# A change to a kernel

A Trainium2 kernel in Tile. Each change is traced through the code before it is run; then its result is given, and at the end why.

## The inputs

From the reference program:

~~~python
kernel_name = 'mk_sandwich_d1_jaxref_r4_72d827'
_drawn_inputs = setup_inputs
def setup_inputs(seed: int=0):
    np.random.seed(seed)
    _w = jnp.asarray
    def _L0_attn_setup():
        import jax, jax.numpy as jnp
        import numpy as np
        D_MODEL = 256
        NUM_HEADS = 16
        D_H = D_MODEL // NUM_HEADS
        BATCH, SEQ = (4, 512)
        key = jax.random.key(seed)
        kx, kq, kk, kv, ko = jax.random.split(key, 5)
        sigma = (2.0 / (D_MODEL + D_MODEL)) ** 0.5
        def trunc(k):
            return jax.random.truncated_normal(k, -3.0, 3.0, (D_MODEL, D_MODEL), dtype=jnp.float32) * sigma
        return {'x': jax.random.normal(kx, (BATCH, SEQ, D_MODEL), dtype=jnp.float32), 'Wq': trunc(kq), 'Wk': trunc(kk), 'Wv': trunc(kv), 'Wo': trunc(ko)}
    _L0_attn_in = _L0_attn_setup()
    def _L0_ffn_setup():
        import jax, jax.numpy as jnp
        import numpy as np
        ALPHA = 1.702
        LIMIT = 7.0
        TOP_K = 2
        key = jax.random.key(seed)
        ks = jax.random.split(key, 4)
        B, S, H, E, I = (2, 256, 256, 8, 512)
        return {'hidden_states': jax.random.normal(ks[0], (B, S, H), jnp.float32), 'router_weight': jax.random.normal(ks[1], (E, H), jnp.float32), 'router_bias': jnp.zeros((E,), jnp.float32), 'gate_up_proj': jax.random.normal(ks[2], (E, H, 2 * I), jnp.float32) * 0.02, 'gate_up_bias': jnp.zeros((E, 2 * I), jnp.float32), 'down_proj': jax.random.normal(ks[3], (E, I, H), jnp.float32) * 0.02, 'down_bias': jnp.zeros((E, H), jnp.float32)}
    _L0_ffn_in = _L0_ffn_setup()
    _d = {'L0_attn_x': _L0_attn_in['x'], 'L0_attn_Wq': _L0_attn_in['Wq'], 'L0_attn_Wk': _L0_attn_in['Wk'], 'L0_attn_Wv': _L0_attn_in['Wv'], 'L0_attn_Wo': _L0_attn_in['Wo'], 'L0_ffn_router_weight': _L0_ffn_in['router_weight'], 'L0_ffn_router_bias': _L0_ffn_in['router_bias'], 'L0_ffn_gate_up_proj': _L0_ffn_in['gate_up_proj'], 'L0_ffn_gate_up_bias': _L0_ffn_in['gate_up_bias'], 'L0_ffn_down_proj': _L0_ffn_in['down_proj'], 'L0_ffn_down_bias': _L0_ffn_in['down_bias']}
    _x0 = _d['L0_attn_x']
    _d['L0_attn_x'] = jax.random.normal(jax.random.fold_in(jax.random.key(seed), 1), (8, 1024, 256), dtype=_x0.dtype)
    del _x0
    return _d
def setup_inputs(seed=0):
    import zlib
    import numpy as np
    out = dict(_drawn_inputs(seed))
    spreads = {'L0_ffn_router_bias': (0.0, 0.486),
     'L0_ffn_gate_up_bias': (0.0, 0.1),
     'L0_ffn_down_bias': (0.0, 0.1)}
    factors = {}
    for name, (base, spread) in spreads.items():
        noise = np.random.default_rng([zlib.crc32(name.encode()), seed]).standard_normal(out[name].shape)
        drawn = base * np.exp(spread * noise) if base else spread * noise
        out[name] = jnp.asarray(drawn.astype(out[name].dtype))
    for name, factor in factors.items():
        out[name] = (out[name] * factor).astype(out[name].dtype)
    return out
~~~

## The kernel

This version passes the check below. Parts that the changes do not touch are left out, as marked.

~~~python
import itertools
from collections import deque
from contextlib import ExitStack
import concourse.bass as bass
import concourse.tile as tile
from concourse import mybir
from concourse.bass import ds, ts
from concourse.masks import make_identity
from concourse._compat import with_exitstack
F32 = mybir.dt.float32
AF = mybir.ActivationFunctionType
ALU = mybir.AluOpType
AX = mybir.AxisListType
PSUM = bass.MemoryType.PSUM
P = 128
EPS = 1e-5
NEG = -3.0e38
ALPHA = 1.702
LIMIT = 7.0
def lockstep(*gens):
    live = list(gens)
    while live:
        for g in list(live):
            if next(g, "end") == "end":
                live.remove(g)
# ... lines 26 to 41 left out
):
    nc = tc.nc
    B, S, D = x.shape
    H = 16
    DH = D // H
    HS = 32
    HG = P // HS
    NG = H // HG
    VS = DH + 1
    KT = D // P
    NB = S // P
    QC = 512
    NC = S // QC
    E = router_w.shape[0]
    FF = down.shape[1]
    FT = FF // P
    TB = 512
    NT = B * S // TB
    NTB = TB // P
    I32 = mybir.dt.int32
    TOPK = 2
    TS = 256
    TN = TS // P
    R = B * S + TS
    ROWS = E * R + TS
    NTILES = (B * S * TOPK - E) // TS + E
    const = ctx.enter_context(tc.tile_pool(name="const", bufs=1))
    small = ctx.enter_context(tc.tile_pool(name="small", bufs=4))
    dram = ctx.enter_context(tc.tile_pool(name="dram", bufs=1, space=bass.MemoryType.DRAM))
    x1_dram = [
        dram.tile([P, NTB, D], F32, tag=f"x1d{t}", name=f"x1d{t}") for t in range(NT)
    ]
    xs_dram = dram.tile([ROWS, D], F32, name="xsd")
    ys_dram = dram.tile([NTILES * TS, D], F32, name="ysd")
    bias_dram = dram.tile([E, P, 2 * FT + D], F32, name="biasd")
    x_t = x.rearrange("b (t n p) d -> (b t) p n d", p=P, n=NTB)
    out_t = out.rearrange("b (t n p) d -> (b t) p n d", p=P, n=NTB)
    ident = const.tile([P, P], F32, name="ident")
    make_identity(nc, ident)
    nhalf = const.tile([P, NTB], F32, name="nhalf")
    nc.gpsimd.memset(nhalf, -0.5)
    cmask = const.tile([P, QC], F32, name="cmask")
# ... lines 84 to 88 left out
    lower = const.tile([P, NTB, E, E], F32, name="lower")
# ... lines 90 to 94 left out
    upper = const.tile([P, NTB, E, E], F32, name="upper")
# ... lines 96 to 100 left out
    before = const.tile([P, P], F32, name="before")
# ... lines 102 to 106 left out
    ones = const.tile([P, P], F32, name="ones")
    nc.gpsimd.memset(ones, 1.0)
    region = const.tile([P, NTB, E], F32, name="region")
# ... lines 110 to 113 left out
    zeros = const.tile([P, TN, D], F32, name="zeros")
    nc.gpsimd.memset(zeros, 0.0)
    wT = {
        name: const.tile([P, KT, D], F32, name=f"w{name}T") for name in ("q", "k", "v", "o")
    }
    rwT = const.tile([P, KT, E], F32, name="rwT")
    rbias = const.tile([P, NTB, E], F32, name="rbias")
    slots = const.tile([P, NT, TOPK, NTB], I32, name="slots")
    is_r = const.tile([P, NT, TOPK, NTB, E], F32, name="is_r")
    chosen_w = const.tile([P, NT, TOPK, NTB], F32, name="chosen_w")
    count = const.tile([P, E], F32, name="count")
    nc.gpsimd.memset(count, 0.0)
    attn = ExitStack()
    xp = attn.enter_context(tc.tile_pool(name="xload", bufs=2))
    def load_x(b):
        xt = xp.tile([P, NB, D], F32, tag="x", name=f"x_{b}")
        for t in range(NB // NTB):
            nc.sync.dma_start(out=xt[:, ts(t, NTB), :], in_=x_t[b * (NB // NTB) + t])
        return xt
    xs = {0: load_x(0)}
    with tc.tile_pool(name="wprep", bufs=2) as wp, tc.tile_pool(
        name="wprep_ps", bufs=2, space=PSUM
    ) as wps:
        for name, w in (("q", wq), ("k", wk), ("v", wv), ("o", wo)):
            wr = wp.tile([P, KT, D], F32, tag="wr")
            nc.sync.dma_start(out=wr, in_=w.rearrange("(t p) i -> p t i", p=P))
            for kt in range(KT):
                ps = wps.tile([P, KT, P], F32, tag="wps")
# ... lines 142 to 148 left out
        rwr = wp.tile([E, D], F32, tag="rwr")
        nc.sync.dma_start(out=rwr, in_=router_w)
        ps = wps.tile([P, KT, E], F32, tag="wps")
        for kt in range(KT):
            nc.tensor.transpose(ps[:, kt, :], rwr[:, ts(kt, P)], ident[:E, :E])
        nc.vector.tensor_copy(rwT, ps)
        gubr = wp.tile([E * 2 * FT, P], F32, tag="gubr")
        nc.sync.dma_start(out=gubr, in_=gate_up_b.rearrange("e (c p) -> (e c) p", p=P))
        ps = wps.tile([P, E * 2 * FT], F32, tag="wps")
        nc.tensor.transpose(ps, gubr, ident[: E * 2 * FT, : E * 2 * FT])
        bias = wp.tile([P, E, 2 * FT + D], F32, tag="bias")
# ... lines 160 to 170 left out
    def ln_stats(src, nb):
        st = small.tile([P, NTB, 6], F32, tag="st", name="st")
        mv = small.tile([P, NTB, 2], F32, tag="mv", name="mv")
        for n in range(nb):
            nc.vector.bn_stats(st[:, n, :], src[:, n, :])
            nc.vector.bn_aggr(mv[:, n, :], st[:, n, :])
        ve = small.tile([P, NTB], F32, tag="ve", name="ve")
        nc.vector.tensor_scalar(
            ve[:, :nb], mv[:, :nb, 1:2].rearrange("p n c -> p (n c)"), EPS, None, ALU.add
        )
        rstd = small.tile([P, NTB], F32, tag="rstd", name="rstd")
        nc.gpsimd.tensor_tensor(rstd[:, :nb], ve[:, :nb], nhalf[:, :nb], ALU.pow)
        return mv, rstd
    def ln_apply(dst, src, mv, rstd, n):
        nc.vector.tensor_scalar(
            dst, src, mv[:, n, 0:1], rstd[:, n : n + 1], ALU.subtract, ALU.mult
        )
    with attn:
        ap1 = attn.enter_context(tc.tile_pool(name="attn1", bufs=1))
        ap2 = attn.enter_context(tc.tile_pool(name="attn2", bufs=2))
        ptp = attn.enter_context(tc.tile_pool(name="pt", bufs=3))
        ps_a = attn.enter_context(tc.tile_pool(name="ps_a", bufs=3, space=PSUM))
        ps_b = attn.enter_context(tc.tile_pool(name="ps_b", bufs=3, space=PSUM))
        ps_v = attn.enter_context(tc.tile_pool(name="ps_v", bufs=1, space=PSUM))
        ps_m = attn.enter_context(tc.tile_pool(name="ps_m", bufs=1, space=PSUM))
        NU = 3
        vps, qPs, kPs = [], [], []
        uns, xnTs = {}, {}
        for i in range(2):
            vp = ap1.tile([P, NB, H * VS + HS - VS], F32, name=f"vpad{i}")
            nc.gpsimd.memset(vp, 1.0)
            vps.append(vp)
        for i in range(NU):
            qPs.append(ap1.tile([P, S], F32, name=f"qP{i}"))
            kp = ap1.tile([P, S], F32, name=f"kP{i}")
            nc.gpsimd.memset(kp, 1.0)
            kPs.append(kp)
        def prep(b):
            xt = xs[b]
            xnT = ap1.tile([P, KT, S], F32, tag="xnT", name=f"xnT_{b}")
            xnTs[b] = xnT
            for t in range(NB // NTB):
                mv, rstd = ln_stats(xt[:, ts(t, NTB), :], NTB)
                yield
                xn = ap2.tile([P, NTB, D], F32, tag="xn", name=f"xn_{b}_{t}")
                for n in range(NTB):
                    ln_apply(xn[:, n, :], xt[:, t * NTB + n, :], mv, rstd, n)
                yield
                for kt in range(KT):
                    ps = ps_m.tile([P, NTB, P], F32, tag="m", name=f"xps_{b}_{t}_{kt}")
                    for n in range(NTB):
                        nc.tensor.transpose(ps[:, n, :], xn[:, n, ts(kt, P)], ident)
                    nc.scalar.copy(xnT[:, kt, ts(t, TB)], ps.rearrange("p n c -> p (n c)"))
                    yield
            for n2 in range(NB // 2):
                ps = ps_m.tile([P, 2, D], F32, tag="m", name=f"vps_{b}_{n2}")
                for k in range(2):
                    for kt in range(KT):
                        nc.tensor.matmul(
                            ps[:, k, :], lhsT=xnT[:, kt, ts(2 * n2 + k, P)], rhs=wT["v"][:, kt, :],
                            start=(kt == 0), stop=(kt == KT - 1),
                        )
                nc.scalar.copy(
                    vps[b % 2][:, ts(n2, 2), : H * VS].rearrange(
                        "p n (h c) -> p n h c", c=VS
                    )[:, :, :, :DH],
                    ps.rearrange("p n (h d) -> p n h d", d=DH),
                )
                yield
        def project(b):
            for g2 in range(NG // 2):
                for name in ("q", "k"):
                    un = ap1.tile([P, S], F32, tag=f"un{name}{g2}", name=f"un{name}_{b}_{g2}")
                    uns[b, g2, name] = un
                    for c in range(NC):
                        ps = ps_m.tile([P, QC], F32, tag="m", name=f"pj{name}_{b}_{g2}_{c}")
                        for kt in range(KT):
                            nc.tensor.matmul(
                                ps, lhsT=wT[name][:, kt, ts(g2, P)], rhs=xnTs[b][:, kt, ts(c, QC)],
                                start=(kt == 0), stop=(kt == KT - 1),
                            )
                        nc.scalar.copy(un[:, ts(c, QC)], ps)
                        yield
        def spread(u):
            b, g = divmod(u, NG)
            for name, dsts in (("q", qPs), ("k", kPs)):
                for hh in range(HG):
                    nc.sync.dma_start(
                        out=dsts[u % NU][ds(hh * HS, DH), :],
                        in_=uns[b, g // 2, name][ds((g % 2 * HG + hh) * DH, DH), :],
                    )
        A_TILES, B_TILES = [], []
# ... lines 263 to 267 left out
        def maxima_tiles(u):
            b, g = divmod(u, NG)
            qP, kP = qPs[u % NU], kPs[u % NU]
            mx = ap2.tile([P, HG, NB, NC], F32, tag="mx", name=f"mx_{u}")
            nc.gpsimd.memset(mx, NEG)
            def rows(c):
                n = QC // P
                nm = ap2.tile([P, HG, n], F32, tag="nm", name=f"nm_{u}_{c}")
                nc.vector.tensor_reduce(nm, mx[:, :, ts(c, n), :], AX.X, ALU.max, negate=True)
                yield
                ps = ps_m.tile([HG * n, P], F32, tag="m", name=f"nmps_{u}_{c}")
                nc.tensor.transpose(ps, nm.rearrange("p h i -> p (h i)"), ident)
                nmT = ap2.tile([HG * n, P], F32, tag="nmT", name=f"nmT_{u}_{c}")
                nc.vector.tensor_copy(nmT, ps)
                for hh in range(HG):
                    nc.sync.dma_start(
                        out=qP[hh * HS + DH : hh * HS + DH + 1, ts(c, QC)].rearrange(
                            "o (i q) -> o i q", q=P
                        ),
                        in_=nmT[ts(hh, n), :],
                    )
                yield
            left = {c: sum(i * P // QC == c for i, _, _ in A_TILES) for c in range(NC)}
            def head(k, hh):
                i, c, w = A_TILES[k]
                r = ds(hh * HS, DH)
                ps = ps_a.tile([P, QC], F32, tag="a", name=f"sa_{u}_{k}_{hh}")
                def scores():
                    nc.tensor.matmul(
                        ps[:, :w], lhsT=qP[r, ts(i, P)], rhs=kP[r, ds(c * QC, w)],
                        start=True, stop=True,
                    )
                def reduce():
                    m = mx[:, hh, i, c : c + 1]
                    if c == i * P // QC:
                        nc.vector.tensor_tensor_reduce(
                            out=ps[:, :w], in0=ps[:, :w], in1=cmask[:, QC - w :],
                            scale=1.0, scalar=NEG, op0=ALU.add, op1=ALU.max, accum_out=m,
                        )
                    else:
                        nc.vector.tensor_reduce(m, ps[:, :w], AX.X, ALU.max)
                return scores, reduce
            def done(k):
                c = A_TILES[k][0] * P // QC
                left[c] -= 1
                if not left[c]:
                    back.appendleft(rows(c))
            return head, done
        def values_tiles(u):
            b, g = divmod(u, NG)
            qP, kP, vp = qPs[u % NU], kPs[u % NU], vps[b % 2]
            state = {}
            def head(k, hh):
                c, j, off = B_TILES[k]
                if k not in state:
                    state[k] = ptp.tile([P, HG, QC], F32, tag="pT", name=f"pT_{u}_{k}")
                pT = state[k]
                r = ds(hh * HS, VS)
                ps = ps_b.tile([P, QC], F32, tag="b", name=f"sb_{u}_{k}_{hh}")
                def scores():
                    nc.tensor.matmul(
                        ps[:, off:], lhsT=kP[r, ts(j, P)], rhs=qP[r, ds(c * QC + off, QC - off)],
                        start=True, stop=True,
                    )
                def exps():
                    nc.scalar.activation(pT[:, hh, off:], ps[:, off:], AF.Exp)
                return scores, exps
            def masked(k):
                c, j, off = B_TILES[k]
                if j * P >= c * QC:
                    d = state[k][:, :, off : off + P]
                    nc.gpsimd.affine_select(
                        out=d, in_=d, compare_op=ALU.is_ge, fill=0.0,
                        base=0, pattern=[[0, HG], [1, P]], channel_multiplier=-1,
                    )
            def weighted(k):
                c, j, off = B_TILES[k]
                last = j == (c + 1) * QC // P - 1
                if j == 0:
                    state["av"] = ps_v.tile([P, QC], F32, tag="v", name=f"av_{u}_{c}")
                av, pT = state["av"], state.pop(k)
                for hh in range(HG):
                    nc.tensor.matmul(
                        av[ds(hh * HS, HS), off:],
                        lhsT=vp[:, j, ds((g * HG + hh) * VS, HS)],
                        rhs=pT[:, hh, off:],
                        start=(j == 0), stop=last,
                    )
                if last:
                    avs = ap2.tile([P, QC], F32, tag="avs", name=f"avs_{u}_{c}")
                    nc.scalar.copy(avs, av)
                    back.appendleft(normalize(u, c, avs))
            return head, masked, weighted
        a_toks = {}
        def normalize(u, c, avs):
            b, g = divmod(u, NG)
            n = QC // P
            if (b, c) not in a_toks:
                a_toks[b, c] = ap2.tile([P, n, H, DH], F32, tag=f"atok{c}", name=f"atok_{b}_{c}")
            a = a_toks[b, c]
            ps = ps_m.tile([P, n, P], F32, tag="m", name=f"avt_{u}_{c}")
            for i in range(n):
                nc.tensor.transpose(ps[:, i, :], avs[:, ts(i, P)], ident)
            ph = ps.rearrange("p i (h r) -> p i h r", r=HS)
            rec = ap2.tile([P, n, HG], F32, tag="rec", name=f"rec_{u}_{c}")
            nc.vector.reciprocal(rec, ph[:, :, :, DH : DH + 1].rearrange("p i h o -> p i (h o)"))
            nc.vector.tensor_tensor(
                a[:, :, ts(g, HG), :], ph[:, :, :, :DH],
                rec.unsqueeze(3).to_broadcast([P, n, HG, DH]), ALU.mult,
            )
            if g == NG - 1:
                back.appendleft(finish(b, c))
            yield
        def finish(b, c):
            a = a_toks.pop((b, c)).rearrange("p n h d -> p n (h d)")
            aT = ap2.tile([P, KT, QC], F32, tag="aT", name=f"aT_{b}_{c}")
            for kt in range(KT):
                ps = ps_m.tile([P, NTB, P], F32, tag="m", name=f"aps_{b}_{c}_{kt}")
                for n in range(NTB):
                    nc.tensor.transpose(ps[:, n, :], a[:, n, ts(kt, P)], ident)
                nc.scalar.copy(aT[:, kt, :], ps.rearrange("p n q -> p (n q)"))
                yield
            y = ap2.tile([P, NTB, D], F32, tag="y", name=f"y_{b}_{c}")
            for n2 in range(NTB // 2):
                ps = ps_m.tile([P, 2, D], F32, tag="m", name=f"yps_{b}_{c}_{n2}")
                for k in range(2):
                    for kt in range(KT):
                        nc.tensor.matmul(
                            ps[:, k, :], lhsT=aT[:, kt, ts(n2 * 2 + k, P)], rhs=wT["o"][:, kt, :],
                            start=(kt == 0), stop=(kt == KT - 1),
                        )
                nc.scalar.copy(y[:, ts(n2, 2), :], ps)
                yield
            mv, rstd = ln_stats(y, NTB)
            yield
            for n in range(NTB):
                ln_apply(y[:, n, :], y[:, n, :], mv, rstd, n)
            nc.gpsimd.tensor_tensor(y, y, xs[b][:, ts(c, NTB), :], ALU.add)
            nc.sync.dma_start(out=x1_dram[b * NC + c], in_=y)
            back.appendleft(route(b * NC + c, y))
            yield
        def route(t, x1):
            mv, rstd = ln_stats(x1, NTB)
            yield
            xn = ap2.tile([P, NTB, D], F32, tag="xn2", name=f"xn2_{t}")
            for n in range(NTB):
                ln_apply(xn[:, n, :], x1[:, n, :], mv, rstd, n)
            yield
            xT = ap1.tile([P, KT, TB], F32, tag="xT", name=f"xT_{t}")
            for kt in range(KT):
                ps = ps_m.tile([P, NTB, P], F32, tag="m", name=f"x2ps_{t}_{kt}")
                for n in range(NTB):
                    nc.tensor.transpose(ps[:, n, :], xn[:, n, ts(kt, P)], ident)
                nc.scalar.copy(xT[:, kt, :], ps.rearrange("p n c -> p (n c)"))
                yield
            lps = ps_m.tile([P, NTB, E], F32, tag="m", name=f"lps_{t}")
            for n in range(NTB):
                for kt in range(KT):
                    nc.tensor.matmul(
                        lps[:, n, :], lhsT=xT[:, kt, ts(n, P)], rhs=rwT[:, kt, :],
                        start=(kt == 0), stop=(kt == KT - 1),
                    )
            lg = ap2.tile([P, NTB, E], F32, tag="lg", name=f"lg_{t}")
            nc.vector.tensor_tensor(lg, lps, rbias, ALU.add)
            mx = small.tile([P, NTB], F32, tag="lmx", name="lmx")
            nc.vector.tensor_reduce(mx, lg, AX.X, ALU.max)
# ... lines 434 to 436 left out
            sc = ap2.tile([P, NTB, E], F32, tag="sc", name=f"sc_{t}")
# ... lines 438 to 440 left out
            yield
            sm = small.tile([P, NTB], F32, tag="lsm", name="lsm")
            nc.vector.tensor_reduce(sm, sc, AX.X, ALU.add)
            nc.vector.reciprocal(sm, sm)
            nc.vector.tensor_tensor(
                sc, sc, sm.unsqueeze(2).to_broadcast([P, NTB, E]), ALU.mult
            )
            rank = ap2.tile([P, NTB, E], F32, tag="rank", name=f"rank_{t}")
            s_j = sc.unsqueeze(2).to_broadcast([P, NTB, E, E])
            s_e = sc.unsqueeze(3).to_broadcast([P, NTB, E, E])
            gt = ap1.tile([P, NTB, E, E], F32, tag="gt", name=f"gt_{t}")
            ge = ap1.tile([P, NTB, E, E], F32, tag="ge", name=f"ge_{t}")
            nc.vector.tensor_tensor(gt, s_j, s_e, ALU.is_gt)
            nc.vector.tensor_tensor(ge, s_j, s_e, ALU.is_ge)
            nc.vector.tensor_tensor(gt, gt, upper, ALU.mult)
            nc.vector.tensor_tensor(ge, ge, lower, ALU.mult)
            nc.vector.tensor_tensor(ge, ge, gt, ALU.add)
            nc.vector.tensor_reduce(rank, ge, AX.X, ALU.add)
            yield
            chosen = ap2.tile([P, NTB, E], F32, tag="chosen", name=f"chosen_{t}")
            for r in range(TOPK):
                nc.vector.tensor_scalar(is_r[:, t, r], rank, float(r), None, ALU.is_equal)
            nc.vector.tensor_scalar(chosen, rank, float(TOPK), None, ALU.is_lt)
            cps = ps_m.tile([P, 2, NTB, E], F32, tag="m", name=f"cps_{t}")
            for k, m in enumerate((before, ones)):
                nc.tensor.matmul(
                    cps[:, k].rearrange("p n e -> p (n e)"), lhsT=m,
                    rhs=chosen.rearrange("p n e -> p (n e)"), start=True, stop=True,
                )
            slot = ap2.tile([P, NTB, E], F32, tag="slot", name=f"slot_{t}")
            nc.vector.tensor_tensor(slot, cps[:, 0], region, ALU.add)
            for n in range(NTB):
                nc.vector.tensor_tensor(slot[:, n, :], slot[:, n, :], count, ALU.add)
                nc.vector.tensor_tensor(count, count, cps[:, 1, n, :], ALU.add)
            yield
            for of, dst in ((slot, slots), (sc, chosen_w)):
                pick = ap2.tile([P, TOPK, NTB, E], F32, tag="pick", name=f"pick_{t}")
# ... lines 478 to 480 left out
                if dst is slots:
                    sf = ap2.tile([P, TOPK, NTB], F32, tag="sf", name=f"sf_{t}")
                    nc.vector.tensor_reduce(sf, pick, AX.X, ALU.add)
                    nc.vector.tensor_copy(slots[:, t], sf)
                else:
                    nc.vector.tensor_reduce(chosen_w[:, t], pick, AX.X, ALU.add)
            for n in range(NTB):
                for r in range(TOPK):
                    nc.gpsimd.indirect_dma_start(
                        out=xs_dram[:, :],
                        out_offset=bass.IndirectOffsetOnAxis(ap=slots[:, t, r, n : n + 1], axis=0),
                        in_=xn[:, n, :], in_offset=None,
                    )
            yield
        back = deque()
        def pump(n):
            while n and back:
                job = back[0]
                if next(job, "end") == "end":
                    back.remove(job)
                else:
                    n -= 1
        K = len(A_TILES)
        DELAY = 2
        for _ in itertools.chain(prep(0), project(0)):
            pass
        spread(0)
        second, late = None, deque()
        for u in range(B * NG + 1):
            first = None
            if u < B * NG:
                b, g = divmod(u, NG)
                if b + 1 < B:
                    if g == 2:
                        while back:
                            pump(1)
                        xs[b + 1] = load_x(b + 1)
                        back.append(prep(b + 1))
                    if g == 3:
                        while back:
                            pump(1)
                        back.append(project(b + 1))
                if g < NG - 1:
                    spread(u + 1)
                first = maxima_tiles(u)
            for k in range(K):
                for pair in range(2):
                    heads = []
                    for i in range(2):
                        if first:
                            heads.append(first[0](k, 2 * pair + i))
                        if second:
                            heads.append(second[0](k, 2 * (1 - pair) + i))
                    for scores, _ in reversed(heads):
                        scores()
                    for _, use in heads:
                        use()
                    if not pair and (len(late) > DELAY - 1 or (late and not second)):
                        f, kk = late.popleft()
                        f(kk)
                if first:
                    first[1](k)
                if second:
                    second[1](k)
                    late.append((second[2], k))
                pump(2 if back and len(back) > 2 else 1)
            if u < B * NG and g == NG - 1 and b + 1 < B:
                while back:
                    pump(1)
                spread(u + 1)
            second = values_tiles(u) if first else None
        while late:
            f, kk = late.popleft()
            f(kk)
        while back:
            pump(1)
    m1 = ctx.enter_context(tc.tile_pool(name="moe1", bufs=1))
    m2 = ctx.enter_context(tc.tile_pool(name="moe2", bufs=2))
    m3 = ctx.enter_context(tc.tile_pool(name="moe3", bufs=3))
    ps_gu = ctx.enter_context(tc.tile_pool(name="ps_gu", bufs=4, space=PSUM))
    ps_dn = ctx.enter_context(tc.tile_pool(name="ps_dn", bufs=2, space=PSUM))
    ps_x = ctx.enter_context(tc.tile_pool(name="ps_x", bufs=2, space=PSUM))
    cnt = m1.tile([P, E], I32, name="cnt")
    nc.vector.tensor_scalar(cnt, count, float(TS - 1), None, ALU.add)
    nc.vector.tensor_scalar(cnt, cnt, TS.bit_length() - 1, None, ALU.logical_shift_right)
    ntile = m1.tile([P, E], F32, name="ntile")
    nc.vector.tensor_copy(ntile, cnt)
    ends = m1.tile([P, E], F32, name="ends")
# ... lines 569 to 573 left out
    step = m1.tile([P, E], F32, name="step")
    nc.vector.tensor_scalar(step, ntile, float(-TS), float(R), ALU.mult, ALU.add)
    itile = m1.tile([P, NTILES, E], F32, name="itile")
# ... lines 577 to 580 left out
    past = m1.tile([P, NTILES, E], F32, name="past")
# ... lines 582 to 584 left out
    tab = m1.tile([P, 2, NTILES], F32, name="tab")
# ... lines 586 to 595 left out
    itab = m1.tile([P, 2, NTILES], I32, name="itab")
    nc.vector.tensor_copy(itab, tab)
    shift = m1.tile([P, E], F32, name="shift")
# ... lines 599 to 602 left out
    moved = m1.tile([P, nr, E], F32, name="moved")
# ... lines 604 to 607 left out
    places = m1.tile([P, nr], F32, name="places")
# ... lines 609 to 612 left out
    yslots = m1.tile([P, NT, TOPK, NTB], I32, name="yslots")
    nc.vector.tensor_copy(yslots.rearrange("p t r n -> p (t r n)"), places)
    tail = m1.tile([P, E], F32, name="tail")
    nc.vector.tensor_tensor(tail, count, region[:, 0, :], ALU.add)
    itail = m1.tile([P, E], I32, name="itail")
    nc.vector.tensor_copy(itail, tail)
    def loaded(ap, most):
        return nc.values_load(
            ap, engines=[mybir.EngineType.SP], min_val=0, max_val=most,
            skip_runtime_bounds_check_because="tables made on the chip from counts of tokens",
        )
    def rows(dram_tile, at):
        return dram_tile[ds(at, TS), :].rearrange("(n p) d -> p n d", p=P)
    nc.sync.dma_start(out=rows(xs_dram, E * R), in_=zeros)
    for e in range(E):
        at = loaded(itail[0:1, e : e + 1], E * R)
        nc.sync.dma_start(out=rows(xs_dram, at), in_=zeros)
    def load_tile(i):
        e = loaded(itab[0:1, 0, i : i + 1], E - 1)
        at = loaded(itab[0:1, 1, i : i + 1], E * R)
        xs_sb = m3.tile([P, TN, D], F32, tag="xs", name=f"xs_{i}")
        nc.sync.dma_start(out=xs_sb, in_=rows(xs_dram, at))
        wg = m3.tile([P, KT, 2 * FF], F32, tag="wg", name=f"wg_{i}")
# ... lines 636 to 638 left out
        bs = m3.tile([P, 2 * FT + D], F32, tag="bs", name=f"bs_{i}")
# ... lines 640 to 642 left out
        wd = m3.tile([P, FT, D], F32, tag="wd", name=f"wd_{i}")
# ... lines 644 to 647 left out
    def turned(i, xs_sb):
        ps = ps_x.tile([P, KT, TS], F32, tag="x", name=f"xtps_{i}")
        for kt in range(KT):
            for n in range(TN):
                nc.tensor.transpose(ps[:, kt, ts(n, P)], xs_sb[:, n, ts(kt, P)], ident)
        xT = m2.tile([P, KT, TS], F32, tag="xsT", name=f"xsT_{i}")
        nc.scalar.copy(xT, ps)
        return xT
    def hidden(i, xT, wg, bs, act):
        for f in range(FT):
            ps = ps_gu.tile([P, 2, TS], F32, tag="gu", name=f"gu_{i}_{f}")
# ... lines 659 to 666 left out
            gt = m3.tile([P, TS], F32, tag="gate", name=f"gate_{i}_{f}")
# ... lines 668 to 670 left out
            sg = m3.tile([P, TS], F32, tag="sig", name=f"sig_{i}_{f}")
            nc.scalar.activation(sg, gt, AF.Sigmoid, scale=ALPHA)
            up = m3.tile([P, TS], F32, tag="up", name=f"up_{i}_{f}")
# ... lines 674 to 681 left out
    def lower_half(i, act, wd, bs):
        ps = ps_dn.tile([P, TN, D], F32, tag="dn", name=f"dn_{i}")
# ... lines 684 to 690 left out
        y = m2.tile([P, TN, D], F32, tag="ys", name=f"ys_{i}")
# ... lines 692 to 696 left out
    AHEAD = 2
# ... lines 698 to 700 left out
    for i in range(NTILES):
        if i + AHEAD < NTILES:
            loads[i + AHEAD] = load_tile(i + AHEAD)
        _, wg, bs, wd = loads.pop(i)
        act = m2.tile([P, FT, TS], F32, tag="act", name=f"act_{i}")
# ... lines 706 to 713 left out
    def load_both(t):
        x1 = m3.tile([P, NTB, D], F32, tag="x1", name=f"x1_{t}")
        nc.sync.dma_start(out=x1, in_=x1_dram[t])
        yy = m3.tile([P, TOPK, NTB, D], F32, tag="yy", name=f"yy_{t}")
        for n in range(NTB):
            for r in range(TOPK):
                nc.gpsimd.indirect_dma_start(
                    out=yy[:, r, n, :], out_offset=None, in_=ys_dram[:, :],
                    in_offset=bass.IndirectOffsetOnAxis(ap=yslots[:, t, r, n : n + 1], axis=0),
                )
        return x1, yy
    both = {t: load_both(t) for t in range(2)}
    for t in range(NT):
        if t + 2 < NT:
            both[t + 2] = load_both(t + 2)
        x1, yy = both.pop(t)
        acc = m2.tile([P, NTB, D], F32, tag="acc", name=f"acc_{t}")
# ... lines 731 to 738 left out
        mv, rstd = ln_stats(acc, NTB)
        for n in range(NTB):
            ln_apply(acc[:, n, :], acc[:, n, :], mv, rstd, n)
        o = m2.tile([P, NTB, D], F32, tag="o", name=f"o_{t}")
        nc.gpsimd.tensor_tensor(o, acc, x1, ALU.add)
        nc.sync.dma_start(out=out_t[t], in_=o)
_INS = [
# ... lines 746 to 749 left out
_OUTS = [((8, 1024, 256), "float32")]
def kernel(**inputs):
# ... lines 752 to 758 left out
    for name in _INS:
        a = _np.ascontiguousarray(inputs[name])
        arrays[f"in_{name}_dram"] = a
        args.append(
            nc.dram_tensor(
# ... lines 764 to 766 left out
    for i, (shape, dtype) in enumerate(_OUTS):
        dt = _mybir.dt.from_np(_np.dtype(dtype))
        args.append(nc.dram_tensor(f"out_{i}_dram", shape, dt, kind="ExternalOutput").ap())
# ... lines 770 to 775 left out
~~~

## The check

Each version is built for the chip and then run in the instruction-level simulator with its race detector on. The run must end, and the outputs must be finite and agree with the reference within bounds. A version can fail by a data race, a semaphore race, a deadlock, NaN or inf, wrong values, a read of memory that it has not written, or a refusal by the build. The simulator fills memory that was never written with NaN and refuses most reads of bytes that still belong to an earlier tile. Tile gives a tile its slot at its first write; tiles of one tag take their slots in the order in which the code first writes them, while other ready work may be reordered; a deadlock over slots is found when the kernel is built.

## Change 1, to the kernel above

~~~diff
--- before.py
+++ after.py
@@ -168,19 +168,28 @@
         nc.sync.dma_start(out=bias_dram.rearrange("e p c -> p e c"), in_=bias)
         for n in range(NTB):
             nc.sync.dma_start(out=rbias[:, n, :], in_=router_b.partition_broadcast(P))
-    def ln_stats(src, nb):
+    def ln_steps(src, nb):
         st = small.tile([P, NTB, 6], F32, tag="st", name="st")
         mv = small.tile([P, NTB, 2], F32, tag="mv", name="mv")
         for n in range(nb):
             nc.vector.bn_stats(st[:, n, :], src[:, n, :])
             nc.vector.bn_aggr(mv[:, n, :], st[:, n, :])
+            yield 0, 0.6, 0
         ve = small.tile([P, NTB], F32, tag="ve", name="ve")
         nc.vector.tensor_scalar(
             ve[:, :nb], mv[:, :nb, 1:2].rearrange("p n c -> p (n c)"), EPS, None, ALU.add
         )
         rstd = small.tile([P, NTB], F32, tag="rstd", name="rstd")
         nc.gpsimd.tensor_tensor(rstd[:, :nb], ve[:, :nb], nhalf[:, :nb], ALU.pow)
+        yield 0, 0.3, 0
         return mv, rstd
+    def ln_stats(src, nb):
+        steps = ln_steps(src, nb)
+        while True:
+            try:
+                next(steps)
+            except StopIteration as end:
+                return end.value
     def ln_apply(dst, src, mv, rstd, n):
         nc.vector.tensor_scalar(
             dst, src, mv[:, n, 0:1], rstd[:, n : n + 1], ALU.subtract, ALU.mult
@@ -190,9 +199,8 @@
         ap2 = attn.enter_context(tc.tile_pool(name="attn2", bufs=2))
         ptp = attn.enter_context(tc.tile_pool(name="pt", bufs=3))
         ps_a = attn.enter_context(tc.tile_pool(name="ps_a", bufs=3, space=PSUM))
-        ps_b = attn.enter_context(tc.tile_pool(name="ps_b", bufs=3, space=PSUM))
+        ps_b = attn.enter_context(tc.tile_pool(name="ps_b", bufs=4, space=PSUM))
         ps_v = attn.enter_context(tc.tile_pool(name="ps_v", bufs=1, space=PSUM))
-        ps_m = attn.enter_context(tc.tile_pool(name="ps_m", bufs=1, space=PSUM))
         NU = 3
         vps, qPs, kPs = [], [], []
         uns, xnTs = {}, {}
@@ -210,20 +218,19 @@
             xnT = ap1.tile([P, KT, S], F32, tag="xnT", name=f"xnT_{b}")
             xnTs[b] = xnT
             for t in range(NB // NTB):
-                mv, rstd = ln_stats(xt[:, ts(t, NTB), :], NTB)
-                yield
+                mv, rstd = yield from ln_steps(xt[:, ts(t, NTB), :], NTB)
                 xn = ap2.tile([P, NTB, D], F32, tag="xn", name=f"xn_{b}_{t}")
                 for n in range(NTB):
                     ln_apply(xn[:, n, :], xt[:, t * NTB + n, :], mv, rstd, n)
-                yield
+                    yield 0, 0.45, 0
                 for kt in range(KT):
-                    ps = ps_m.tile([P, NTB, P], F32, tag="m", name=f"xps_{b}_{t}_{kt}")
+                    ps = ps_b.tile([P, NTB, P], F32, tag="b", name=f"xps_{b}_{t}_{kt}")
                     for n in range(NTB):
                         nc.tensor.transpose(ps[:, n, :], xn[:, n, ts(kt, P)], ident)
                     nc.scalar.copy(xnT[:, kt, ts(t, TB)], ps.rearrange("p n c -> p (n c)"))
-                    yield
+                    yield 0.5, 0, 0.6
             for n2 in range(NB // 2):
-                ps = ps_m.tile([P, 2, D], F32, tag="m", name=f"vps_{b}_{n2}")
+                ps = ps_b.tile([P, 2, D], F32, tag="b", name=f"vps_{b}_{n2}")
                 for k in range(2):
                     for kt in range(KT):
                         nc.tensor.matmul(
@@ -236,21 +243,21 @@
                     )[:, :, :, :DH],
                     ps.rearrange("p n (h d) -> p n h d", d=DH),
                 )
-                yield
+                yield 1.75, 0, 0.6
         def project(b):
             for g2 in range(NG // 2):
                 for name in ("q", "k"):
                     un = ap1.tile([P, S], F32, tag=f"un{name}{g2}", name=f"un{name}_{b}_{g2}")
                     uns[b, g2, name] = un
                     for c in range(NC):
-                        ps = ps_m.tile([P, QC], F32, tag="m", name=f"pj{name}_{b}_{g2}_{c}")
+                        ps = ps_b.tile([P, QC], F32, tag="b", name=f"pj{name}_{b}_{g2}_{c}")
                         for kt in range(KT):
                             nc.tensor.matmul(
                                 ps, lhsT=wT[name][:, kt, ts(g2, P)], rhs=xnTs[b][:, kt, ts(c, QC)],
                                 start=(kt == 0), stop=(kt == KT - 1),
                             )
                         nc.scalar.copy(un[:, ts(c, QC)], ps)
-                        yield
+                        yield 1.75, 0, 0.6
         def spread(u):
             b, g = divmod(u, NG)
             for name, dsts in (("q", qPs), ("k", kPs)):
@@ -274,8 +281,8 @@
                 n = QC // P
                 nm = ap2.tile([P, HG, n], F32, tag="nm", name=f"nm_{u}_{c}")
                 nc.vector.tensor_reduce(nm, mx[:, :, ts(c, n), :], AX.X, ALU.max, negate=True)
-                yield
-                ps = ps_m.tile([HG * n, P], F32, tag="m", name=f"nmps_{u}_{c}")
+                yield 0, 0.2, 0
+                ps = ps_b.tile([HG * n, P], F32, tag="b", name=f"nmps_{u}_{c}")
                 nc.tensor.transpose(ps, nm.rearrange("p h i -> p (h i)"), ident)
                 nmT = ap2.tile([HG * n, P], F32, tag="nmT", name=f"nmT_{u}_{c}")
                 nc.vector.tensor_copy(nmT, ps)
@@ -286,7 +293,7 @@
                         ),
                         in_=nmT[ts(hh, n), :],
                     )
-                yield
+                yield 0.1, 0.3, 0
             left = {c: sum(i * P // QC == c for i, _, _ in A_TILES) for c in range(NC)}
             def head(k, hh):
                 i, c, w = A_TILES[k]
@@ -365,7 +372,7 @@
             if (b, c) not in a_toks:
                 a_toks[b, c] = ap2.tile([P, n, H, DH], F32, tag=f"atok{c}", name=f"atok_{b}_{c}")
             a = a_toks[b, c]
-            ps = ps_m.tile([P, n, P], F32, tag="m", name=f"avt_{u}_{c}")
+            ps = ps_b.tile([P, n, P], F32, tag="b", name=f"avt_{u}_{c}")
             for i in range(n):
                 nc.tensor.transpose(ps[:, i, :], avs[:, ts(i, P)], ident)
             ph = ps.rearrange("p i (h r) -> p i h r", r=HS)
@@ -377,19 +384,19 @@
             )
             if g == NG - 1:
                 back.appendleft(finish(b, c))
-            yield
+            yield 0.5, 0.65, 0
         def finish(b, c):
             a = a_toks.pop((b, c)).rearrange("p n h d -> p n (h d)")
             aT = ap2.tile([P, KT, QC], F32, tag="aT", name=f"aT_{b}_{c}")
             for kt in range(KT):
-                ps = ps_m.tile([P, NTB, P], F32, tag="m", name=f"aps_{b}_{c}_{kt}")
+                ps = ps_b.tile([P, NTB, P], F32, tag="b", name=f"aps_{b}_{c}_{kt}")
                 for n in range(NTB):
                     nc.tensor.transpose(ps[:, n, :], a[:, n, ts(kt, P)], ident)
                 nc.scalar.copy(aT[:, kt, :], ps.rearrange("p n q -> p (n q)"))
-                yield
+                yield 0.5, 0, 0.6
             y = ap2.tile([P, NTB, D], F32, tag="y", name=f"y_{b}_{c}")
             for n2 in range(NTB // 2):
-                ps = ps_m.tile([P, 2, D], F32, tag="m", name=f"yps_{b}_{c}_{n2}")
+                ps = ps_b.tile([P, 2, D], F32, tag="b", name=f"yps_{b}_{c}_{n2}")
                 for k in range(2):
                     for kt in range(KT):
                         nc.tensor.matmul(
@@ -397,30 +404,29 @@
                             start=(kt == 0), stop=(kt == KT - 1),
                         )
                 nc.scalar.copy(y[:, ts(n2, 2), :], ps)
-                yield
-            mv, rstd = ln_stats(y, NTB)
-            yield
+                yield 1.75, 0, 0.6
+            mv, rstd = yield from ln_steps(y, NTB)
             for n in range(NTB):
                 ln_apply(y[:, n, :], y[:, n, :], mv, rstd, n)
-            nc.gpsimd.tensor_tensor(y, y, xs[b][:, ts(c, NTB), :], ALU.add)
+                nc.gpsimd.tensor_tensor(y[:, n, :], y[:, n, :], xs[b][:, c * NTB + n, :], ALU.add)
+                yield 0, 0.45, 0
             nc.sync.dma_start(out=x1_dram[b * NC + c], in_=y)
             back.appendleft(route(b * NC + c, y))
-            yield
+            yield 0, 0, 0
         def route(t, x1):
-            mv, rstd = ln_stats(x1, NTB)
-            yield
+            mv, rstd = yield from ln_steps(x1, NTB)
             xn = ap2.tile([P, NTB, D], F32, tag="xn2", name=f"xn2_{t}")
             for n in range(NTB):
                 ln_apply(xn[:, n, :], x1[:, n, :], mv, rstd, n)
-            yield
+                yield 0, 0.45, 0
             xT = ap1.tile([P, KT, TB], F32, tag="xT", name=f"xT_{t}")
             for kt in range(KT):
-                ps = ps_m.tile([P, NTB, P], F32, tag="m", name=f"x2ps_{t}_{kt}")
+                ps = ps_b.tile([P, NTB, P], F32, tag="b", name=f"x2ps_{t}_{kt}")
                 for n in range(NTB):
                     nc.tensor.transpose(ps[:, n, :], xn[:, n, ts(kt, P)], ident)
                 nc.scalar.copy(xT[:, kt, :], ps.rearrange("p n c -> p (n c)"))
-                yield
-            lps = ps_m.tile([P, NTB, E], F32, tag="m", name=f"lps_{t}")
+                yield 0.5, 0, 0.6
+            lps = ps_b.tile([P, NTB, E], F32, tag="b", name=f"lps_{t}")
             for n in range(NTB):
                 for kt in range(KT):
                     nc.tensor.matmul(
@@ -429,6 +435,7 @@
                     )
             lg = ap2.tile([P, NTB, E], F32, tag="lg", name=f"lg_{t}")
             nc.vector.tensor_tensor(lg, lps, rbias, ALU.add)
+            yield 0.9, 0.2, 0
             mx = small.tile([P, NTB], F32, tag="lmx", name="lmx")
             nc.vector.tensor_reduce(mx, lg, AX.X, ALU.max)
             nc.vector.tensor_tensor(
@@ -438,13 +445,14 @@
             nc.scalar.activation(
                 sc.rearrange("p n e -> p (n e)"), lg.rearrange("p n e -> p (n e)"), AF.Exp
             )
-            yield
+            yield 0, 0.4, 0.2
             sm = small.tile([P, NTB], F32, tag="lsm", name="lsm")
             nc.vector.tensor_reduce(sm, sc, AX.X, ALU.add)
             nc.vector.reciprocal(sm, sm)
             nc.vector.tensor_tensor(
                 sc, sc, sm.unsqueeze(2).to_broadcast([P, NTB, E]), ALU.mult
             )
+            yield 0, 0.5, 0
             rank = ap2.tile([P, NTB, E], F32, tag="rank", name=f"rank_{t}")
             s_j = sc.unsqueeze(2).to_broadcast([P, NTB, E, E])
             s_e = sc.unsqueeze(3).to_broadcast([P, NTB, E, E])
@@ -452,27 +460,30 @@
             ge = ap1.tile([P, NTB, E, E], F32, tag="ge", name=f"ge_{t}")
             nc.vector.tensor_tensor(gt, s_j, s_e, ALU.is_gt)
             nc.vector.tensor_tensor(ge, s_j, s_e, ALU.is_ge)
+            yield 0, 0.8, 0
             nc.vector.tensor_tensor(gt, gt, upper, ALU.mult)
             nc.vector.tensor_tensor(ge, ge, lower, ALU.mult)
+            yield 0, 0.8, 0
             nc.vector.tensor_tensor(ge, ge, gt, ALU.add)
             nc.vector.tensor_reduce(rank, ge, AX.X, ALU.add)
-            yield
+            yield 0, 0.8, 0
             chosen = ap2.tile([P, NTB, E], F32, tag="chosen", name=f"chosen_{t}")
             for r in range(TOPK):
                 nc.vector.tensor_scalar(is_r[:, t, r], rank, float(r), None, ALU.is_equal)
             nc.vector.tensor_scalar(chosen, rank, float(TOPK), None, ALU.is_lt)
-            cps = ps_m.tile([P, 2, NTB, E], F32, tag="m", name=f"cps_{t}")
+            cps = ps_b.tile([P, 2, NTB, E], F32, tag="b", name=f"cps_{t}")
             for k, m in enumerate((before, ones)):
                 nc.tensor.matmul(
                     cps[:, k].rearrange("p n e -> p (n e)"), lhsT=m,
                     rhs=chosen.rearrange("p n e -> p (n e)"), start=True, stop=True,
                 )
+            yield 0.2, 0.5, 0
             slot = ap2.tile([P, NTB, E], F32, tag="slot", name=f"slot_{t}")
             nc.vector.tensor_tensor(slot, cps[:, 0], region, ALU.add)
             for n in range(NTB):
                 nc.vector.tensor_tensor(slot[:, n, :], slot[:, n, :], count, ALU.add)
                 nc.vector.tensor_tensor(count, count, cps[:, 1, n, :], ALU.add)
-            yield
+                yield 0, 0.4, 0
             for of, dst in ((slot, slots), (sc, chosen_w)):
                 pick = ap2.tile([P, TOPK, NTB, E], F32, tag="pick", name=f"pick_{t}")
                 nc.vector.tensor_tensor(
@@ -484,6 +495,7 @@
                     nc.vector.tensor_copy(slots[:, t], sf)
                 else:
                     nc.vector.tensor_reduce(chosen_w[:, t], pick, AX.X, ALU.add)
+                yield 0, 0.6, 0
             for n in range(NTB):
                 for r in range(TOPK):
                     nc.gpsimd.indirect_dma_start(
@@ -491,69 +503,77 @@
                         out_offset=bass.IndirectOffsetOnAxis(ap=slots[:, t, r, n : n + 1], axis=0),
                         in_=xn[:, n, :], in_offset=None,
                     )
-            yield
+                    yield 0, 0.1, 0
         back = deque()
-        def pump(n):
-            while n and back:
+        credit = [0.0, 0.0, 0.0]
+        def pump(*us):
+            for i, more in enumerate(us):
+                credit[i] = min(credit[i] + more, 1.0)
+            while back and min(credit) >= 0:
                 job = back[0]
-                if next(job, "end") == "end":
+                cost = next(job, None)
+                if cost is None:
                     back.remove(job)
                 else:
-                    n -= 1
+                    for i, c in enumerate(cost):
+                        credit[i] -= c
+        def finish_all():
+            while back:
+                if next(back[0], None) is None:
+                    back.popleft()
         K = len(A_TILES)
         DELAY = 2
-        for _ in itertools.chain(prep(0), project(0)):
-            pass
-        spread(0)
-        second, late = None, deque()
-        for u in range(B * NG + 1):
-            first = None
-            if u < B * NG:
-                b, g = divmod(u, NG)
-                if b + 1 < B:
-                    if g == 2:
-                        while back:
-                            pump(1)
+        engines = mybir.EngineType
+        with tc.manual_schedule(
+            engines={engines.PE, engines.Activation, engines.DVE, engines.Pool}
+        ):
+            for _ in itertools.chain(prep(0), project(0)):
+                pass
+            spread(0)
+            second, late = None, deque()
+            for u in range(B * NG + 1):
+                first = None
+                if u < B * NG:
+                    b, g = divmod(u, NG)
+                    if b + 1 < B and g == 1:
+                        finish_all()
                         xs[b + 1] = load_x(b + 1)
                         back.append(prep(b + 1))
-                    if g == 3:
-                        while back:
-                            pump(1)
+                    if g < NG - 1:
+                        spread(u + 1)
+                    if b + 1 < B and g == 2:
                         back.append(project(b + 1))
-                if g < NG - 1:
+                    first = maxima_tiles(u)
+                for k in range(K):
+                    for pair in range(2):
+                        heads = []
+                        for i in range(2):
+                            if first:
+                                heads.append(first[0](k, 2 * pair + i))
+                            if second:
+                                heads.append(second[0](k, 2 * (1 - pair) + i))
+                        for scores, _ in heads:
+                            scores()
+                        for _, use in heads:
+                            use()
+                        if not pair and (len(late) > DELAY - 1 or (late and not second)):
+                            f, kk = late.popleft()
+                            f(kk)
+                        if pair:
+                            if first:
+                                first[1](k)
+                            if second:
+                                second[1](k)
+                                late.append((second[2], k))
+                        pump(0.45, 0.4, 0.6)
+                if u < B * NG and g == NG - 1 and b + 1 < B:
+                    finish_all()
                     spread(u + 1)
-                first = maxima_tiles(u)
-            for k in range(K):
-                for pair in range(2):
-                    heads = []
-                    for i in range(2):
-                        if first:
-                            heads.append(first[0](k, 2 * pair + i))
-                        if second:
-                            heads.append(second[0](k, 2 * (1 - pair) + i))
-                    for scores, _ in reversed(heads):
-                        scores()
-                    for _, use in heads:
-                        use()
-                    if not pair and (len(late) > DELAY - 1 or (late and not second)):
-                        f, kk = late.popleft()
-                        f(kk)
-                if first:
-                    first[1](k)
-                if second:
-                    second[1](k)
-                    late.append((second[2], k))
-                pump(2 if back and len(back) > 2 else 1)
-            if u < B * NG and g == NG - 1 and b + 1 < B:
-                while back:
-                    pump(1)
-                spread(u + 1)
-            second = values_tiles(u) if first else None
-        while late:
-            f, kk = late.popleft()
-            f(kk)
-        while back:
-            pump(1)
+                second = values_tiles(u) if first else None
+            while late:
+                f, kk = late.popleft()
+                f(kk)
+            finish_all()
     m1 = ctx.enter_context(tc.tile_pool(name="moe1", bufs=1))
     m2 = ctx.enter_context(tc.tile_pool(name="moe2", bufs=2))
     m3 = ctx.enter_context(tc.tile_pool(name="moe3", bufs=3))
~~~

### Trace

1. The hunks in order.
 - `ln_stats` becomes the generator `ln_steps` plus a wrapper that drains it; `st`, `mv`, `ve`, `rstd` (pool `small`, bufs=4) are the same tiles.
 - `ps_b` goes from 3 to 4 bufs and `ps_m` is removed; every tile with tag "m" moves to tag "b".
 - In `prep`, `project`, `rows`, `normalize`, `finish` and `route`, yields now carry (PE, DVE, ACT) costs and there are more of them. The Pool add in `finish` is split per n.
 - `pump` becomes credit-based, and `finish_all` is new.
 - The main loop sits inside `tc.manual_schedule` for PE, Activation, DVE and Pool. `load_x(b + 1)`/`prep(b + 1)` move from g == 2 to g == 1, `project` from g == 3 to g == 2, scores run in forward order, and there is one pump per pair.

2. `ln_steps`. `return mv, rstd` reaches `yield from` as its value, and the wrapper returns `end.value`. The MoE tail still gets its pair through `ln_stats(acc, NTB)`. Names and bytes are unchanged, so this closes.

3. PSUM count. `ps_a` 3 + `ps_b` 4 + `ps_v` 1 = 8 banks, against 3+3+1+1 = 8 before. The largest moved tile is [P, 4, 128] F32 = 2048 bytes, exactly one bank. The Trainium skill's page on PSUM gives 8 banks of 2 KiB per partition, so space is met.

4. Can tag "b" run out? Each pair writes two "sb" tiles, and `exps` reads both before any job runs. Job tiles are mostly consumed before the next yield. The exception is `cps`, which lives across the yield after its matmuls and then over `yield 0, 0.4, 0` for n = 0..2, about five pumps. During that time it holds one slot and three remain for heads that need two. Slots come from a free pool, so one held `cps` does not block the heads.

5. The split add: `nc.gpsimd.tensor_tensor(y[:, n, :], y[:, n, :], xs[b][:, c * NTB + n, :], ALU.add)`. All operands are in SBUF, which Pool may access; it has no PSUM operand. The index c*NTB + n runs 0..7 over NB = 8. This is legal and gives the same values.

6. `finish_all` and the deque. `normalize` and `finish` call `appendleft` and then yield a tuple, so `next(back[0], None)` is not None and the new front runs next. A job ends without adding another in that segment, so `popleft` removes the right one. The cost (0, 0, 0) is a tuple too, so it does not end a job early.

7. Does `rows(c)` get emitted before `values_tiles` reads row DH of `qP`? The A_TILES and B_TILES lines are left out; the printed `last`/`off` code suggests 4 value tiles for c = 0 and 8 for c = 1, K = 12. The second `rows` job is added at k = 11, pair 1. PE credit can be near -1.75 after a `yield 1.75, 0, 0.6`, and four pumps of 0.45 restore it. A short `normalize` may slip in front at k = 1. The job is then out by about k = 2, before the c = 0 scores at k = 8. No failure shows here.

8. `project` at g == 2. `spread(u + 1)` for g = 3 is emitted above `back.append(project(b + 1))`, so every read of the old `un` tiles precedes the rewrite. `prep(b + 1)` was appended earlier and stays ahead of `project` in the deque. That holds.

9. `load_x(b + 1)` at g == 1. Pool `xload` has bufs=2, so x_2 must take the slot of x_0. The question is whether the last reader of x_0 is already emitted when x_2 is first written and used. That reader is `finish(0, 0)`, through `xs[b][:, c * NTB + n, :]` with b = 0, c = 0.

10. When `finish(0, 0)` appears. Unit 3 (b = 0, g = 3) has its values run as `second` in iteration u = 4. With DELAY = 2, at the end of u = 4 `late` holds the last two tiles. In u = 5, k = 0, pair 0 pops the next to last; k = 1, pair 0 pops the last. Only that last `weighted` call adds `normalize(3, 0)`, which then adds `finish(0, 0)`. So the `finish_all()` at the top of u = 5 (b = 1, g = 1) cannot flush `finish(0, 0)`: the job does not exist yet.

11. What u = 5 emits first. The lines are `finish_all()`, `xs[b + 1] = load_x(b + 1)` (x_2), `back.append(prep(b + 1))`, i.e. prep(2). Then come the k = 0 pumps at pair 0 and pair 1, both before k = 1. Does prep(2) take a step in those two pumps?

12. Credit at that point. In u = 4 `normalize(3, 1)` arrives at k = 9 and starts `finish(0, 1)`. Starting from roughly full credit, the PE steps (0.5 of `normalize`, then 0.5, 0.5, 1.75) leave PE at about zero around k = 11, pair 1. Its DVE steps of 0.6 come later, so the last pump of u = 4 leaves DVE no lower than -0.6. `finish_all` charges no credit. Two pumps of 0.4 give at least 0.2 by k = 0, pair 1, with PE and ACT positive. So prep(2) emits `nc.vector.bn_stats(st[:, n, :], src[:, n, :])` on x_2 at k = 0.

13. The cycle. DVE is in the manual set, so its queue keeps code order: the bn_stats of x_2 stands ahead of everything `finish(0, 0)` puts on DVE. That bn_stats waits for the load of x_2. The load waits for the slot of x_0, which is freed after the Pool add of `finish(0, 0)`. That add of `finish(0, 0)` reads `y` after `ln_apply` on DVE, which is queued behind the bn_stats. The Trainium skill's tensor engine page lists VectorE's queue as strict FIFO, so nothing passes the blocked instruction. The loads are on SP, outside the manual set, but reordering SP does not release x_0.

14. Why the earlier placement escaped. At g == 2 the old loop drained `back` before `load_x(b + 1)`; `finish(b - 1, 0)` had been created at g == 1, k = 1, so x_{b-1} had all its readers emitted. The move by one unit put the load ahead of the creation of its slot's last reader, and the fixed order removes any reordering.

15. Remaining places. In the last batch the g == 1 flush is skipped, so `finish`/`route` of different tiles can nest. `xT`, `gt` and `ge` have one buffer each, so a suspended `route` could block a nested one there as well. This is only possible, and it comes later in the code. `count` updates keep `slot` and `count` adjacent without a yield, so slots stay unique under nesting.

16. Weighing. Space, operands and values close. The wait for x_2 at u = 5 is met first and rests on printed lines; the reservations are how `manual_schedule` treats the order and the hidden tile lists. The forecast is a deadlock over the `xload` slot, most likely found while the kernel is built.

Verdict before the run: it deadlocks (chance of passing: 7 in 100).

### Result

The version deadlocked.

~~~text
DeadlockException: Deadlock detected!
Tile x_2_2439 (needed by I-2440, InstDMACopy from kernel.py::131) is waiting for a slot of tag 'x' of pool 'xload' (bufs=2); all of that tag's slots are held by x_0_123, x_1_538.
Tile sa_5_1_1_2493 (needed by I-2497, InstMatmult from kernel.py::303) is waiting for a slot of tag 'a' of pool 'ps_a' (bufs=3); all of that tag's slots are held by sa_5_0_2_2476, sa_5_0_3_2478, sa_5_1_0_2490.
If the tiles on a line above must be live at the same time, raise bufs= for their tag or give some of them another tag.
  line 790, in kernel: with _tile.TileContext(nc) as tc:
~~~

## Trying a fix

Steps 10 and 13 found it: `x_2_2439` lacks a slot of `x` because `x_0_123` awaits `finish(0, 0)`; `sa_5_1_1_2493` on `ps_a` follows from the blocked VectorE queue. Load and `prep` must follow that job. Likewise, a drain must precede each nested `finish`, including the last batch's (step 15).

~~~diff
--- before.py
+++ after.py
@@ -536,8 +536,6 @@
                 if u < B * NG:
                     b, g = divmod(u, NG)
-                    if b + 1 < B and g == 1:
+                    if g == 1:
                         finish_all()
-                        xs[b + 1] = load_x(b + 1)
-                        back.append(prep(b + 1))
                     if g < NG - 1:
                         spread(u + 1)
@@ -546,4 +544,8 @@
                     first = maxima_tiles(u)
                 for k in range(K):
+                    if k == 2 and g == 1 and b + 1 < B:
+                        finish_all()
+                        xs[b + 1] = load_x(b + 1)
+                        back.append(prep(b + 1))
                     for pair in range(2):
                         heads = []
@@ -571,4 +573,5 @@
                     spread(u + 1)
                 second = values_tiles(u) if first else None
+            finish_all()
             while late:
                 f, kk = late.popleft()
~~~

The last `weighted` of batch b - 1 runs at k = 1, so the drain at k = 2 emits `finish(b - 1, 0)` with its Pool add before the load takes that slot. `prep` also then rewrites `vps` after its last reader. Two other drains keep routes from nesting over single-buffered `xT`, `gt` and `ge`. No tile or byte is added. The remaining risk is another wait in the fixed order, such as over the four `ps_b` slots while `cps` is held. Chance of passing: 85 in 100.

The patched version passed the check.

The run confirms that the moved load and drains give a build and simulation without deadlock; the patched version was not run on a chip. The patch cures the fault, but the drain at k = 2 emits the rest of `finish` and `route` at once, outside the credit pacing. Of "a drain must precede each nested `finish`": queueing these jobs with `append` could serve too. Of "Load and `prep` must follow that job": the cycle asks it of `prep`, whose `bn_stats` blocks the VectorE queue. Whether the load, on a queue outside the fixed set, had to move as well was not tested. Neither other drain was tested alone, so both are unproven.

## Why change 1 failed

The rule comes from the code and the message: under a fixed engine order, the last reader of a slot, with the work that feeds it, has to stand ahead of any consumer of that slot's next tile in each fixed queue that this reader or that work uses. `finish_all()` drains only the jobs in `back` and those that they add, not those that `late` has still to create. Before the change, `late` had created that job before the drain at `g == 2`, so all of it was emitted before the load.

On a chip. The build stops while the instructions are being ordered, so no program exists and nothing reaches a chip.

The trace in hindsight. Steps 9 to 13 reach the real cause, and step 10 decides it. Step 12's bound, "by k = 0, pair 1", is loose: sa_5_0_2 is still held, so bn_stats was likely emitted in pair 0's pump. A recount agrees: the last pump of u = 4, even with the `rows` costs 0.2 and 0.3, leaves DVE positive, and +0.4 keeps it so. Steps 7 and 12 rest on K = 12, inferred from left-out tile lists, and step 13 on the meaning of the manual set, which the slots held in the failing run support. Step 15's nesting was not shown by the failing run, which stopped earlier, and the patched version drains `back` before it can arise, so it stays possible and untested.

To carry over. When a load into a rotating tag moves earlier and engines are put in a fixed order, find where the last reader of the reused slot is emitted, delayed jobs included, and check that no consumer of the new tile precedes it on an engine that this reader depends on.
